# Two-layer sequence model: retention, scaled feed-forward, tanh-state scan and channel mixing

A Trainium2 kernel in Tile, and a series of changes to it. Each change is traced through the code, then its result is given.

`phase1` computes a retention layer over 16 units (8 chunks of 128 positions, two batch pairs each), splitting fp32 operands into high and low float32r parts for TensorE, and it writes `x1`, its features and the mixer weights to DRAM. `misses` records whether the feed-forward weights survive rounding to float32r, and a flag read from it selects `phase2(True)` or `phase2(False)`. `phase2` runs three units at once: the feed-forward of unit i, the layer norm, projections and scan of unit i-1, and the channel mixing of unit i-2, interleaved by `merge` according to the windows in `W2`. Each phase takes its working tiles from its own SBUF pool `p` and one PSUM pool; in `phase2` the tags `B` (3 buffers) and `C` (5) take all eight 2 KiB banks of a partition. Semaphores come from the tracked accesses of each tile, and a slot passes to the next tile of its tag once every access to the earlier one is done.

## The inputs

The reference program's inputs, by name, type and shape:

~~~text
L0_attn_X: float32 [4, 1024, 256]
L0_attn_W_Q: float32 [8, 256, 32]
L0_attn_W_K: float32 [8, 256, 32]
L0_attn_W_V: float32 [8, 256, 32]
L0_attn_W_G: float32 [256, 256]
L0_attn_W_O: float32 [256, 256]
L0_attn_gn_weight: float32 [256]
L0_attn_gn_bias: float32 [256]
L0_ffn_w1_w: float32 [1024, 256]
L0_ffn_w1_s: float32 [1024]
L0_ffn_w2_w: float32 [1024, 256]
L0_ffn_w2_s: float32 [1024]
L0_ffn_h1_w: float32 [1024, 1024]
L0_ffn_h1_s: float32 [1024]
L0_ffn_h2_w: float32 [1024, 1024]
L0_ffn_h2_s: float32 [1024]
L0_ffn_w3_w: float32 [256, 1024]
L0_ffn_w3_s: float32 [256]
L1_attn_W_k: float32 [256, 256]
L1_attn_W_v: float32 [256, 256]
L1_attn_W_q: float32 [256, 256]
L1_ffn_W_r: float32 [256, 256]
L1_ffn_W_k: float32 [256, 256]
L1_ffn_W_v: float32 [256, 256]
L1_ffn_mu_r: float32 [256]
L1_ffn_mu_k: float32 [256]
~~~

## The kernel

This version passes the check below.

~~~python
import math
from contextlib import ExitStack
import numpy as np
import concourse.bass as bass
import concourse.tile as tile
from concourse import mybir
from concourse._compat import with_exitstack
F32 = mybir.dt.float32
FPR = mybir.dt.float32r
I32 = mybir.dt.int32
AF = mybir.ActivationFunctionType
ALU = mybir.AluOpType
AX = mybir.AxisListType
PSUM = bass.MemoryType.PSUM
DRAM = bass.MemoryType.DRAM
B, L, D = 4, 1024, 256
H, E = 8, 32
HID = 1024
P = 128
NC = L // P
NU = 2 * NC
EPS = 1e-5
MAGIC = float(0x5F3759DF)
def merge(*streams):
    order = []
    for s, (steps, lo, hi) in enumerate(streams):
        n = len(steps)
        for k, f in enumerate(steps):
            order.append((lo + (hi - lo) * (k + 0.5) / n, s, k, f))
    order.sort(key=lambda t: t[:3])
    for _, _, _, f in order:
        f()
W1 = ((0.0, 1.0), (0.0, 1.0), (0.0, 1.0))
W2 = ((0.0, 1.0), (0.0, 1.0), (0.25, 1.0))
@with_exitstack
def tile_kernel(ctx: ExitStack, tc: tile.TileContext, a: dict, out: bass.AP, mode="if"):
    nc = tc.nc
    V, S, G, T = nc.vector, nc.scalar, nc.gpsimd, nc.tensor
    cp = ctx.enter_context(tc.tile_pool(name="const", bufs=1))
    dp = ctx.enter_context(tc.tile_pool(name="dram", bufs=1, space=DRAM))
    def cons(name, shape, dt=F32):
        return cp.tile(shape, dt, name=name, tag=name)
    psum = [None]
    def bank(tag, n, shape=None):
        t = psum[0].tile([P, 512], F32, name=tag, tag=tag, bufs=n)
        if shape is None:
            return t
        if len(shape) == 1:
            return t[:, : shape[0]]
        return t[:, : int(np.prod(shape))].rearrange(
            "p (a b c) -> p a b c" if len(shape) == 3 else "p (a b) -> p a b",
            **dict(zip("abc", shape)))
    ident = cons("ident", [P, P])
    nc.sync.dma_start(ident, a["ident"])
    vecs = cons("vecs", [P, 40])
    nc.sync.dma_start(vecs, a["vecs"])
    s1, s2 = vecs[:, 0:8], vecs[:, 8:16]
    hs = (vecs[:, 16:24], vecs[:, 24:32])
    gw, gb = vecs[:, 32:34], vecs[:, 34:36]
    mu = vecs[:, 36:40]
    w3s = cons("w3s", [P, D])
    nc.sync.dma_start(w3s, a["w3s"])
    onem = cons("onem", [P, 4])
    V.tensor_scalar(onem, mu, -1.0, 1.0, ALU.mult, ALU.add)
    FW = 22 * HID
    wf = cons("wf", [P, FW], FPR)
    w1v = wf[:, 0:2048].rearrange("p (k o) -> p k o", k=2)
    w2v = wf[:, 2048:4096].rearrange("p (k o) -> p k o", k=2)
    hv = [wf[:, 4096 + 8192 * j : 12288 + 8192 * j].rearrange("p (k o) -> p k o", k=8) for j in (0, 1)]
    w3v = wf[:, 20480:22528].rearrange("p (k o) -> p k o", k=8)
    NW = 22
    misses = cons("misses", [P, NW])
    wl_d = dp.tile([NW, P, 1024], FPR, name="wl_d", tag="wl_d")
    w1_d = [dp.tile([P, 2, 2, D], FPR, name=f"w1_d{i}", tag=f"w1_d{i}") for i in range(6)]
    wh_d = dp.tile([NW, P, 1024], FPR, name="wh_d", tag="wh_d")
    x1_d = [dp.tile([P, 2, D], F32, name=f"x1_d{i}", tag=f"x1_d{i}") for i in range(NU)]
    xh_d = [dp.tile([P, 2, D], FPR, name=f"xh_d{i}", tag=f"xh_d{i}") for i in range(NU)]
    xl_d = [dp.tile([P, 2, D], FPR, name=f"xl_d{i}", tag=f"xl_d{i}") for i in range(NU)]
    def rsqrt(pool, v, n, tag):
        y = pool.tile([P, n], F32, name=tag + "y", tag=tag + "y", bufs=2)
        t = pool.tile([P, n], F32, name=tag + "t", tag=tag + "t", bufs=2)
        V.tensor_scalar(y.bitcast(I32), v.bitcast(I32), -0.5, MAGIC, ALU.mult, ALU.add)
        for _ in range(3):
            V.tensor_tensor(t, y, y, ALU.mult)
            V.scalar_tensor_tensor(t, t, -0.5, v, ALU.mult, ALU.mult)
            V.scalar_tensor_tensor(y, t, 1.5, y, ALU.add, ALU.mult)
        return y
    def layernorm(pool, r, o, tag):
        st = pool.tile([P, 2, 6], F32, name=tag + "st", tag=tag + "st", bufs=2)
        mv = pool.tile([P, 2, 2], F32, name=tag + "mv", tag=tag + "mv", bufs=2)
        v = pool.tile([P, 2], F32, name=tag + "v", tag=tag + "v", bufs=2)
        for b in range(2):
            V.bn_stats(st[:, b, :], r[:, b, :])
            V.bn_aggr(mv[:, b, :], st[:, b, :])
        V.tensor_scalar(v, mv[:, :, 1], EPS, None, ALU.add)
        y = rsqrt(pool, v, 2, tag)
        V.scalar_tensor_tensor(v, mv[:, :, 0], -1.0, y, ALU.mult, ALU.mult)
        for b in range(2):
            S.activation(o[:, b, :], r[:, b, :], AF.Identity, bias=v[:, b : b + 1], scale=y[:, b : b + 1])
    def to_features(pt, x):
        for kc in range(2):
            for b in range(2):
                T.transpose(pt[:, kc, b, :], x[:, b, kc * P : (kc + 1) * P], ident)
    def split(hi, lo, src):
        S.copy(hi, src)
        V.tensor_tensor(lo, src, hi, ALU.subtract)
    def phase1():
        with ExitStack() as c1:
            p = c1.enter_context(tc.tile_pool(name="p1", bufs=1))
            psum[0] = c1.enter_context(tc.tile_pool(name="ps1", bufs=1, space=PSUM))
            def tl(name, shape, dt=F32, bufs=2):
                return p.tile(shape, dt, name=name, tag=name, bufs=bufs)
            mask = tl("mask", [P, P], bufs=1)
            nc.sync.dma_start(mask, a["mask"])
            loaded = {}
            def load(i):
                c, hb = divmod(i, 2)
                xf = tl("xf", [P, 2, D], bufs=1)
                nc.sync.dma_start(xf, a["xfeat"][i])
                if hb == 0:
                    tab = tl("tab", [P, 2, 512])
                    nc.sync.dma_start(tab, a["tab"][c])
                    loaded["tab", c] = tab
                loaded[i] = xf
            load(0)
            wvm = tl("wvm", [P, 2, H], bufs=1)
            wqh, wql = tl("wqh", [P, 2, 768], FPR, 1), tl("wql", [P, 2, 768], FPR, 1)
            goh, gol = tl("goh", [P, 2, 512], FPR, 1), tl("gol", [P, 2, 512], FPR, 1)
            for k in range(2):
                st = tl("ws", [P, 1024])[:, :768]
                nc.sync.dma_start(st, a["wqkv"][:, k])
                wv = st[:, 512:768].rearrange("p (h v) -> p h v", v=E)
                V.tensor_reduce(wvm[:, k, :], wv, AX.X, ALU.add)
                V.scalar_tensor_tensor(wv, wvm[:, k, :].unsqueeze(2).broadcast_to([P, H, E]), -1.0 / E, wv, ALU.mult, ALU.add)
                split(wqh[:, k], wql[:, k], st)
            st = tl("ws", [P, 1024]).rearrange("p (k o) -> p k o", k=2)
            nc.sync.dma_start(st, a["wgo"])
            split(goh, gol, st)
            sret = tl("sret", [P, B, 2, E], bufs=1)
            V.memset(sret, 0.0)
            qx = [tl(f"qx{j}", [P, 2, 4, P], bufs=1) for j in range(4)]
            for t in qx:
                G.memset(t, 0.0)
            def weight(j):
                ws = tl("ws", [P, 1024])
                nc.sync.dma_start(ws, a["wf"][j])
                sl = wf[:, 1024 * j : 1024 * j + 1024]
                S.copy(sl, ws)
                V.scalar_tensor_tensor(ws, ws, 1.0, sl, ALU.mult, ALU.not_equal, accum_out=misses[:, j : j + 1])
            def pair():
                return [tl(n, [P, 2, 2 * P], FPR) for n in ("fh", "fl")]
            def small(j):
                st = tl("ws", [P, 1024])[:, :512].rearrange("p (k o) -> p k o", k=2)
                nc.sync.dma_start(st, a["wl1"][j])
                h, l = pair()
                split(h, l, st)
                for w, t in enumerate((h, l)):
                    nc.sync.dma_start(w1_d[j][:, w].bitcast(F32), t.bitcast(F32))
            def steps(i):
                c, hb = divmod(i, 2)
                s = {}
                first, mid, last = [], [], []
                def a_split():
                    xf = loaded[i]
                    s["tab"] = loaded["tab", c]
                    s["xh"], s["xl"] = tl("xh", [P, 2, 2, P], FPR), tl("xl", [P, 2, 2, P], FPR)
                    xfv = xf.rearrange("p k (b n) -> p k b n", b=2)
                    split(s["xh"], s["xl"], xfv)
                    if i + 1 < NU:
                        load(i + 1)
                first.append(a_split)
                def tokmm(o, b, wh, wl, sl, xh=None, xl=None):
                    xh, xl = xh or s["xh"], xl or s["xl"]
                    k = 0
                    for kc in range(2):
                        for x_, w_ in ((xh, wh), (xl, wh), (xh, wl)):
                            T.matmul(o, x_[:, kc, b, :], w_[:, kc, sl], start=(k == 0), stop=(k == 5))
                            k += 1
                def a_qk(b):
                    def f():
                        o = bank("A", 3)
                        tokmm(o, b, wqh, wql, slice(0, 512))
                        tab = s["tab"]
                        t1 = tl("qk", [P, 512], bufs=5)
                        V.tensor_tensor(t1, o, tab[:, 0, :], ALU.mult)
                        t2 = tl("t2", [P, 512], bufs=1)
                        ov = o.rearrange("p (m t) -> p m t", t=2)
                        tv = tab[:, 1, :].rearrange("p (m t) -> p m t", t=2)
                        t2v = t2.rearrange("p (m t) -> p m t", t=2)
                        V.tensor_tensor(t2v, ov[:, :, ::-1], tv, ALU.mult)
                        V.tensor_tensor(t1, t1, t2, ALU.add)
                        s["qk", b] = t1
                    return f
                def a_v():
                    o = bank("A", 3, [2, D])
                    for b in range(2):
                        tokmm(o[:, b, :], b, wqh, wql, slice(512, 768))
                    s["v"] = tl("v", [P, 2, D])
                    S.copy(s["v"], o)
                def a_g():
                    o = bank("A", 3, [2, D])
                    for fc in range(2):
                        k = 0
                        for kc in range(2):
                            for w_, x_ in ((goh, s["xh"]), (goh, s["xl"]), (gol, s["xh"])):
                                T.matmul(o[:, fc, :], w_[:, kc, fc * P : (fc + 1) * P],
                                         x_[:, kc].rearrange("p b n -> p (b n)"), start=(k == 0), stop=(k == 5))
                                k += 1
                    s["sg"] = tl("sg", [P, 2, D], bufs=3)
                    S.activation(s["sg"], o, AF.Silu)
                def a_tr(b):
                    def f():
                        o = bank("A", 3, [2, 2, P])
                        qk = s["qk", b]
                        for w in range(2):
                            for fc in range(2):
                                T.transpose(o[:, w, fc, :], qk[:, w * D + fc * P : w * D + (fc + 1) * P], ident)
                        kt = tl("kt", [P, 2, P], bufs=3)
                        S.copy(kt, o[:, 1])
                        for h in range(4):
                            r = slice(32 * h, 32 * h + 32)
                            S.copy(qx[2 * hb + b][r, :, h, :], o[r, 0])
                        s["kt", b] = kt
                    return f
                def a_sc(b, fc):
                    def f():
                        o = bank("A2", 3)
                        T.matmul(o, s["kt", b][:, fc, :], qx[2 * hb + b][:, fc].rearrange("p h n -> p (h n)"), start=True, stop=True)
                        sc = tl("sc", [P, 4, P], bufs=3)
                        V.tensor_tensor(sc, o.rearrange("p (h n) -> p h n", h=4),
                                        mask.unsqueeze(1).broadcast_to([P, 4, P]), ALU.mult)
                        s["sc", b, fc] = sc
                    return f
                def a_av(b, fc):
                    def f():
                        if b == 0 and fc == 0:
                            s["y"] = bank("A2", 3, [2, 2, P])
                        for h in range(4):
                            r = slice(32 * h, 32 * h + 32)
                            o = s["y"][r, fc, b, :]
                            if c:
                                T.matmul(o, sret[:, 2 * hb + b, fc, :], qx[2 * hb + b][:, fc, h, :], start=True, stop=False)
                            T.matmul(o, s["v"][:, b, fc * P + 32 * h : fc * P + 32 * h + 32], s["sc", b, fc][:, h, :],
                                     start=(c == 0), stop=True)
                    return f
                def a_st():
                    if c == NC - 1:
                        return
                    o = bank("A2", 3, [2, 2, E])
                    for b in range(2):
                        for fc in range(2):
                            for h in range(4):
                                r = slice(32 * h, 32 * h + 32)
                                T.matmul(o[r, b, fc, :], s["qk", b][:, D + fc * P + 32 * h : D + fc * P + 32 * h + 32],
                                         s["v"][:, b, fc * P + 32 * h : fc * P + 32 * h + 32], start=True, stop=True)
                    sv = sret[:, 2 * hb : 2 * hb + 2]
                    V.tensor_tensor(sv, o, sv, ALU.add)
                first += [a_qk(0), a_qk(1), a_v, a_tr(0), a_g, a_tr(1)]
                for b in range(2):
                    for fc in range(2):
                        mid.append(a_sc(b, fc))
                        if b or fc:
                            q = 2 * b + fc - 1
                            mid.append(a_av(q // 2, q % 2))
                mid += [a_av(1, 1), a_st]
                def b_y():
                    yt = tl("yt", [P, 2, 2, P], bufs=1)
                    S.copy(yt, s["y"])
                    o = bank("A3", 2, [2, D])
                    s["xt"] = tl("xt", [P, 2, D])
                    nc.sync.dma_start(s["xt"], a["xtok"][i])
                    for fc in range(2):
                        for b in range(2):
                            T.transpose(o[:, b, fc * P : (fc + 1) * P], yt[:, fc, b, :], ident)
                    ysq = tl("ysq", [P, 16, E], bufs=1)
                    ov = o.rearrange("p b (h v) -> p (b h) v", v=E)
                    S.activation(ysq, ov, AF.Square)
                    ss = tl("ss", [P, 16])
                    V.tensor_reduce(ss, ysq, AX.X, ALU.add)
                    vv = tl("vv", [P, 16])
                    V.tensor_scalar(vv, ss, 1.0 / E, EPS, ALU.mult, ALU.add)
                    y = rsqrt(p, vv, 16, "rt")
                    yn = tl("yn", [P, 16, E], bufs=1)
                    V.tensor_tensor(yn, ov, y.unsqueeze(2).broadcast_to([P, 16, E]), ALU.mult)
                    s["yn"] = yn.rearrange("p (b h) v -> p b (h v)", b=2)
                def b_z():
                    o = bank("A3", 2, [2, 2, P])
                    to_features(o, s["yn"])
                    z = tl("z", [P, 2, 2, P], bufs=1)
                    for fc in range(2):
                        S.activation(z[:, fc], o[:, fc], AF.Identity, bias=gb[:, fc : fc + 1], scale=gw[:, fc : fc + 1])
                    V.tensor_tensor(z, z, s["sg"].rearrange("p f (b n) -> p f b n", b=2), ALU.mult)
                    s["zh"], s["zl"] = [t.rearrange("p k (b n) -> p k b n", b=2) for t in pair()]
                    split(s["zh"], s["zl"], z)
                def b_o():
                    o = bank("A3", 2, [2, D])
                    for b in range(2):
                        tokmm(o[:, b, :], b, goh, gol, slice(256, 512), s["zh"], s["zl"])
                    x1 = tl("x1", [P, 2, D], bufs=1)
                    V.tensor_tensor(x1, o, s["xt"], ALU.add)
                    layernorm(p, x1, x1, "l1")
                    nc.sync.dma_start(x1_d[i], x1)
                    s["x1"] = x1
                def b_t():
                    o = bank("A3", 2, [2, 2, P])
                    to_features(o, s["x1"])
                    x1h, x1l = pair()
                    split(x1h, x1l, o.rearrange("p k b n -> p k (b n)"))
                    nc.sync.dma_start(xh_d[i].bitcast(F32), x1h.bitcast(F32))
                    nc.sync.dma_start(xl_d[i].bitcast(F32), x1l.bitcast(F32))
                last += [b_y, b_z, b_o, b_t]
                return first, mid, last
            work = [lambda j=j: weight(j) for j in range(NW)] + [lambda j=j: small(j) for j in range(6)]
            st = {}
            for i in range(NU + 2):
                if i < NU:
                    st[i] = steps(i)
                extra = []
                if i >= 1:
                    extra, work = work[:2], work[2:]
                streams = [(st[k][n], *W1[n]) for n, k in ((2, i - 2), (1, i - 1), (0, i)) if 0 <= k < NU]
                merge(*streams, (extra, 0, 1))
            assert not work
    def phase2(exact):
        with ExitStack() as c2:
            p = c2.enter_context(tc.tile_pool(name=f"p2{exact}", bufs=1))
            psum[0] = c2.enter_context(tc.tile_pool(name=f"ps2{exact}", bufs=1, space=PSUM))
            def tl(name, shape, dt=F32, bufs=2):
                return p.tile(shape, dt, name=name, tag=name, bufs=bufs)
            if not exact:
                for j in range(NW):
                    ws = tl("tmp", [P, 32, 8, 8], bufs=1).rearrange("p a b c -> p (a b c)")[:, :1024]
                    nc.sync.dma_start(ws, a["wf"][j])
                    wl = tl("gh", [P, 8, 2 * P], FPR).rearrange("p a b -> p (a b)")[:, :1024]
                    V.tensor_tensor(wl, ws, wf[:, 1024 * j : 1024 * j + 1024], ALU.subtract)
                    nc.sync.dma_start(wl_d[j].bitcast(F32), wl.bitcast(F32))
                    if j < 4 or j >= 20:
                        nc.sync.dma_start(wh_d[j].bitcast(F32), wf[:, 1024 * j : 1024 * j + 1024].bitcast(F32))
            state = [None]
            carry = [tl(f"carry{h}", [P, 2, 2, 1], bufs=1) for h in range(2)]
            for t in carry:
                V.memset(t, 0.0)
            x2s = {}
            loaded = {}
            def load(i):
                xh, xl = tl("xh", [P, 2, 2 * P], FPR, 1), tl("xl", [P, 2, 2 * P], FPR, 1)
                nc.sync.dma_start(xh.bitcast(F32), xh_d[i].bitcast(F32))
                nc.sync.dma_start(xl.bitcast(F32), xl_d[i].bitcast(F32))
                loaded[i] = (xh, xl)
            slot = [0]
            def stream(parts):
                o = (0, 2048, 20480)[slot[0] % 3]
                slot[0] += 1
                views = []
                for src, j, row, nk, no in parts:
                    tv = wf[:, o : o + nk * no].rearrange("p (k o) -> p k o", k=nk)
                    o += nk * no
                    for k in range(nk):
                        q, c_ = divmod(j + k * row, 1024)
                        nc.sync.dma_start(tv[:, k, :].bitcast(F32), src[q, :, c_ : c_ + no].bitcast(F32))
                    views.append(tv)
                return views
            def ffn(i):
                steps = []
                s = {}
                def begin():
                    s["xh"], s["xl"] = loaded[i]
                    s["g", 0] = (tl("gh", [P, 8, 2 * P], FPR), tl("gl", [P, 8, 2 * P], FPR))
                def mm(o, w, wl, m, ml, xh, xl, nk):
                    n = nk * (2 if exact else 3)
                    k = 0
                    for kc in range(nk):
                        for x_ in (xh, xl):
                            T.matmul(o, w[:, kc, m * P : (m + 1) * P], x_[:, kc, :], start=(k == 0), stop=(k == n - 1))
                            k += 1
                        if not exact:
                            T.matmul(o, wl[:, kc, ml * P : (ml + 1) * P], xh[:, kc, :], start=False, stop=(k == n - 1))
                            k += 1
                def gate(fp):
                    def f():
                        if fp == 0:
                            begin()
                        g = tl("g", [P, 2, 2 * P])
                        if exact:
                            w = [(w1v, None, 2 * fp), (w2v, None, 2 * fp)]
                        else:
                            w = stream([(d, 2048 * m + 2 * P * fp, HID, 2, 2 * P) for m in range(2) for d in (wh_d, wl_d)])
                            w = [(w[0], w[1], 0), (w[2], w[3], 0)]
                        for q in range(2):
                            fo = 2 * fp + q
                            o = bank("B", 3, [2, 2 * P])
                            for m, (h_, l_, at) in enumerate(w):
                                mm(o[:, m, :], h_, l_, at + q, q, s["xh"], s["xl"], 2)
                            sl = tl("sl", [P, 2 * P])
                            S.activation(sl, o[:, 0, :], AF.Silu, scale=s1[:, fo : fo + 1])
                            V.scalar_tensor_tensor(g[:, q, :], o[:, 1, :], s2[:, fo : fo + 1], sl, ALU.mult, ALU.mult)
                        gh, gl = s["g", 0]
                        split(gh[:, 2 * fp : 2 * fp + 2, :], gl[:, 2 * fp : 2 * fp + 2, :], g)
                    return f
                steps += [gate(fp) for fp in range(4)]
                def hidden(j, fp):
                    def f():
                        if fp == 0:
                            s["g", j + 1] = (tl("gh", [P, 8, 2 * P], FPR), tl("gl", [P, 8, 2 * P], FPR))
                            if j == 0:
                                if i + 1 < NU:
                                    load(i + 1)
                                s["x1"] = tl("x1", [P, 2, D], bufs=1)
                                nc.sync.dma_start(s["x1"], x1_d[i])
                        xh, xl = s["g", j]
                        gh, gl = s["g", j + 1]
                        o = bank("B", 3, [2, 2 * P])
                        g = tl("g", [P, 2, 2 * P])
                        wl = None if exact else stream([(wl_d, 4096 + 8192 * j + 2 * P * fp, HID, 8, 2 * P)])[0]
                        for q in range(2):
                            fo = 2 * fp + q
                            mm(o[:, q, :], hv[j], wl, fo, q, xh, xl, 8)
                            S.activation(g[:, q, :], o[:, q, :], AF.Gelu, scale=hs[j][:, fo : fo + 1])
                        split(gh[:, 2 * fp : 2 * fp + 2, :], gl[:, 2 * fp : 2 * fp + 2, :], g)
                    return f
                for j in range(2):
                    steps += [hidden(j, fp) for fp in range(4)]
                def down():
                    o = bank("B", 3, [2, D])
                    xh, xl = s["g", 2]
                    n = 8 * (2 if exact else 3)
                    wh, wl = w3v, None
                    if not exact:
                        wh, wl = [stream([(d, 20480, D, 8, D)])[0] for d in (wh_d, wl_d)]
                    for b in range(2):
                        k = 0
                        bs = slice(b * P, (b + 1) * P)
                        for kc in range(8):
                            for x_, w_ in [(xh, wh), (xl, wh)] + ([] if exact else [(xh, wl)]):
                                T.matmul(o[:, b, :], x_[:, kc, bs], w_[:, kc, :], start=(k == 0), stop=(k == n - 1))
                                k += 1
                    s["o"] = o
                def ln():
                    o = s["o"]
                    r = tl("x2", [P, 2, D], bufs=3)
                    V.tensor_tensor(r, o, w3s.unsqueeze(1).broadcast_to([P, 2, D]), ALU.mult)
                    V.tensor_tensor(r, r, s["x1"], ALU.add)
                    layernorm(p, r, r, "l2")
                    s["x2"] = r
                def feat():
                    o = bank("C", 5, [2, 2, P])
                    to_features(o, s["x2"])
                    x2h, x2l = tl("x2h", [P, 2, 2, P], FPR, 1), tl("x2l", [P, 2, 2, P], FPR, 1)
                    split(x2h, x2l, o)
                    x2s[i] = (s["x2"], x2h, x2l)
                steps.append(down)
                return steps, [ln, feat]
            def mixer(i):
                c, hb = divmod(i, 2)
                s = {}
                steps, last = [], []
                def weights(j):
                    t = tl("wl1", [P, 2, 2, D], FPR)
                    nc.sync.dma_start(t.bitcast(F32), w1_d[j].bitcast(F32))
                    s["w", j] = t
                def tokmm(j, xh, xl):
                    o = bank("C", 5, [2, D])
                    w = s["w", j]
                    for b in range(2):
                        k = 0
                        for kc in range(2):
                            for x_, w_ in ((xh, 0), (xl, 0), (xh, 1)):
                                T.matmul(o[:, b, :], x_[:, kc, b, :], w[:, w_, kc, :], start=(k == 0), stop=(k == 5))
                                k += 1
                    return o
                def proj(j):
                    def f():
                        _, xh, xl = x2s[i]
                        if j == 0:
                            s["kvq"] = tl("kvq", [P, 3, 2, D], bufs=1)
                            weights(0)
                        weights(j + 1)
                        S.copy(s["kvq"][:, j], tokmm(j, xh, xl))
                    return f
                steps += [proj(j) for j in range(3)]
                def norm():
                    kvq = s["kvq"]
                    k_ = kvq[:, 0].rearrange("p b (n j) -> p (b n) j", j=8)
                    sq = tl("ta", [P, 64, 8])
                    S.activation(sq, k_, AF.Square)
                    n2 = tl("n2", [P, 64], bufs=1)
                    V.tensor_reduce(n2, sq, AX.X, ALU.add)
                    y = rsqrt(p, n2, 64, "kn")
                    V.tensor_tensor(y, y, n2, ALU.mult)
                    V.tensor_scalar(y, y, 1e-6, None, ALU.add)
                    V.reciprocal(n2, y)
                    V.tensor_tensor(k_, k_, n2.unsqueeze(2).broadcast_to([P, 64, 8]), ALU.mult)
                    s["o"] = tl("o", [P, 2, D])
                steps.append(norm)
                def scan(b):
                    def f():
                        kvq = s["kvq"]
                        kn = kvq[:, 0, b].rearrange("p (n j) -> p n j", j=8)
                        v = kvq[:, 1, b].rearrange("p (n j) -> p n j", j=8)
                        q = kvq[:, 2, b].rearrange("p (n j) -> p n j", j=8)
                        knb = kn.unsqueeze(2).broadcast_to([P, 32, 8, 8])
                        tmp = tl("tmp", [P, 32, 8, 8], bufs=1)
                        new = tl("S8", [P, 32, 8, 8])
                        old = state[0]
                        if hb == 0 and b == 0:
                            V.tensor_tensor(tmp, v.unsqueeze(3).broadcast_to([P, 32, 8, 8]), knb, ALU.mult)
                        else:
                            V.tensor_tensor(tmp, old, knb, ALU.mult)
                            rr = tl("rr", [P, 32, 8], bufs=1)
                            V.tensor_reduce(rr, tmp, AX.X, ALU.add)
                            V.tensor_tensor(rr, v, rr, ALU.subtract)
                            V.tensor_tensor(tmp, rr.unsqueeze(3).broadcast_to([P, 32, 8, 8]), knb, ALU.mult)
                            V.tensor_tensor(tmp, tmp, old, ALU.add)
                        S.activation(new, tmp, AF.Tanh)
                        state[0] = new
                        pq = tl("pq", [P, 32, 8, 8], bufs=1)
                        o = s["o"][:, b].rearrange("p (n j) -> p n j", j=8)
                        for h in range(0, 32, 8):
                            n = slice(h, h + 8)
                            G.tensor_tensor(pq[:, n], new[:, n], q[:, n].unsqueeze(2).broadcast_to([P, 8, 8, 8]), ALU.mult)
                        for h in range(0, 32, 16):
                            n = slice(h, h + 16)
                            G.tensor_tensor(pq[:, n, :, 0:4], pq[:, n, :, 0:4], pq[:, n, :, 4:8], ALU.add)
                        G.tensor_tensor(pq[:, :, :, 0:2], pq[:, :, :, 0:2], pq[:, :, :, 2:4], ALU.add)
                        G.tensor_tensor(o.unsqueeze(3), pq[:, :, :, 0:1], pq[:, :, :, 1:2], ALU.add)
                    return f
                def post():
                    o = s["o"]
                    t = tl("ta", [P, 2, D])
                    S.activation(t, o, AF.Silu)
                    V.tensor_tensor(t, t, o, ALU.mult)
                    V.tensor_tensor(o, t, x2s[i][0], ALU.add)
                    layernorm(p, o, o, "l3")
                    s["x3"] = o
                steps += [scan(0), scan(1)]
                last.append(post)
                def shift():
                    o = bank("C", 5, [2, 2, P])
                    to_features(o, s["x3"])
                    xs = tl("xs", [P, 2, 2, P + 1], bufs=1)
                    S.copy(xs[:, :, :, 1:], o)
                    G.tensor_copy(xs[:, :, :, 0:1], carry[hb])
                    G.tensor_copy(carry[hb], xs[:, :, :, P:])
                    for w in range(2):
                        t = tl("ta", [P, 2, 2, P])
                        for kc in range(2):
                            m = 2 * w + kc
                            S.activation(t[:, kc], xs[:, kc, :, 0:P], AF.Copy, scale=onem[:, m : m + 1])
                            V.scalar_tensor_tensor(t[:, kc], xs[:, kc, :, 1:], mu[:, m : m + 1], t[:, kc], ALU.mult, ALU.add)
                        h_, l_ = tl("mh", [P, 2, 2, P], FPR, 1), tl("ml", [P, 2, 2, P], FPR, 1)
                        split(h_, l_, t)
                        s["m", w] = (h_, l_)
                last.append(shift)
                def featmm(j, xh, xl):
                    o = bank("C", 5, [2, 2 * P])
                    w = s["w", j]
                    for fc in range(2):
                        k = 0
                        for kc in range(2):
                            for w_, x_ in ((0, xh), (0, xl), (1, xh)):
                                T.matmul(o[:, fc, :], w[:, w_, kc, fc * P : (fc + 1) * P],
                                         x_[:, kc].rearrange("p b n -> p (b n)"), start=(k == 0), stop=(k == 5))
                                k += 1
                    return o
                def kk():
                    weights(5)
                    o = featmm(4, *s["m", 1])
                    t = tl("ta", [P, 2, 2, P])
                    tv = t.rearrange("p k b n -> p k (b n)")
                    S.activation(tv, o, AF.Relu)
                    S.activation(tv, tv, AF.Square)
                    s["kh"], s["kl"] = tl("mh", [P, 2, 2, P], FPR, 1), tl("ml", [P, 2, 2, P], FPR, 1)
                    split(s["kh"], s["kl"], t)
                def rr():
                    weights(4)
                    o = tokmm(3, *s["m", 0])
                    s["th"] = tl("ta", [P, 2, D])
                    S.activation(s["th"], o, AF.Tanh, scale=0.5)
                def fin():
                    o = tokmm(5, s["kh"], s["kl"])
                    t, y = s["th"], s["x3"]
                    V.scalar_tensor_tensor(t, t, 1.0, o, ALU.add, ALU.mult)
                    V.scalar_tensor_tensor(y, t, 0.5, y, ALU.mult, ALU.add)
                    layernorm(p, y, y, "l4")
                    for b in range(2):
                        nc.sync.dma_start(out[2 * hb + b, c * P : (c + 1) * P, :], y[:, b, :])
                last += [rr, kk, fin]
                return steps, last
            load(0)
            ff, mx = {}, {}
            for i in range(NU + 2):
                if i < NU:
                    ff[i] = ffn(i)
                    mx[i] = mixer(i)
                streams = []
                if i >= 2:
                    streams.append((mx[i - 2][1], *W2[2]))
                if 1 <= i <= NU:
                    streams.append((ff[i - 1][1] + mx[i - 1][0], *W2[1]))
                if i < NU:
                    streams.append((ff[i][0], *W2[0]))
                merge(*streams)
    phase1()
    if mode != "if":
        phase2(mode == "exact")
        return
    with tc.tile_pool(name="flag", bufs=1) as p, tc.tile_pool(name="fps", bufs=1, space=PSUM) as q:
        tot = p.tile([P, 2], F32, name="tot")
        V.tensor_reduce(tot[:, 0:1], misses, AX.X, ALU.add)
        V.memset(tot[:, 1:2], 1.0)
        o = q.tile([P, 512], F32, name="o")
        T.matmul(o[0:1, 0:1], tot[:, 0:1], tot[:, 1:2], start=True, stop=True)
        flag = cons("flag", [1, 1], I32)
        V.tensor_copy(flag, o[0:1, 0:1])
    inexact = nc.values_load(flag[0:1, 0:1])
    with tc.If(inexact == 0) as cmp:
        phase2(True)
    with cmp.Else():
        phase2(False)
_TAB = None
def _tables():
    f = np.float32
    half = E // 2
    pos = np.arange(L, dtype=f)
    base = ((np.arange(0, E, 2, dtype=f) + f(0.4 * E)) / f(1.4 * E)).astype(f)
    inv_freq = (f(1.0) / f(10000.0) ** (np.arange(half, dtype=f) / f(half))).astype(f)
    ang = (pos[:, None] * inv_freq[None, :]).astype(f).astype(np.float64)
    scale = base.astype(np.float64)[None, :] ** (pos[:, None].astype(np.float64) / 512.0)
    gam = (f(1.0) - np.exp(np.linspace(math.log(1.0 / 32.0), math.log(1.0 / 512.0), H)).astype(f)).astype(f)
    lg = np.log(gam).astype(f).astype(np.float64)
    dec = np.exp(pos[:, None].astype(np.float64) * lg[None, :])
    cos, sin = np.cos(ang), np.sin(ang)
    tab = np.zeros((L, 2, 2, H, E))
    for w, (sc, dd) in enumerate(((scale, dec), (1.0 / scale, 1.0 / dec))):
        tab[:, 0, w] = np.repeat(cos * sc, 2, axis=-1)[:, None, :] * dd[:, :, None]
        sg = np.stack([-sin * sc, sin * sc], axis=-1).reshape(L, E)
        tab[:, 1, w] = sg[:, None, :] * dd[:, :, None]
    return np.ascontiguousarray(tab.reshape(NC, P, 2, 512).astype(f))
def _layout(i):
    g = lambda n: np.asarray(i[n])
    rows = lambda m: np.ascontiguousarray(m.reshape(-1, P, m.shape[1]).transpose(1, 0, 2))
    col = lambda v: v.reshape(-1, P).T
    x = g("L0_attn_X")
    r = {}
    xu = x.reshape(2, 2, NC, P, D).transpose(2, 0, 3, 1, 4).reshape(NU, P, 2, D)
    r["xtok"] = xu
    r["xfeat"] = xu.reshape(NU, P, 2, 2, P).transpose(0, 4, 3, 2, 1).reshape(NU, P, 2, D)
    heads = lambda w: w.transpose(1, 0, 2).reshape(D, D)
    r["wqkv"] = rows(np.concatenate([heads(g(f"L0_attn_W_{n}")) for n in "QKV"], axis=1))
    r["wgo"] = rows(np.concatenate([g("L0_attn_W_G"), g("L0_attn_W_O")], axis=1))
    r["wl1"] = np.stack([rows(g(f"L1_{n}").T) for n in ("attn_W_k", "attn_W_v", "attn_W_q", "ffn_W_r", "ffn_W_k", "ffn_W_v")])
    wf = np.concatenate([rows(g(f"L0_ffn_{n}_w").T).reshape(P, -1) for n in ("w1", "w2", "h1", "h2", "w3")], axis=1)
    r["wf"] = wf.reshape(P, 22, 1024).transpose(1, 0, 2)
    r["vecs"] = np.concatenate([col(g(n)) for n in (
        "L0_ffn_w1_s", "L0_ffn_w2_s", "L0_ffn_h1_s", "L0_ffn_h2_s", "L0_attn_gn_weight", "L0_attn_gn_bias",
        "L1_ffn_mu_r", "L1_ffn_mu_k")], axis=1)
    r["w3s"] = np.broadcast_to(g("L0_ffn_w3_s"), (P, D))
    r["ident"] = np.eye(P, dtype=np.float32)
    r["mask"] = np.triu(np.ones((P, P), dtype=np.float32))
    r["tab"] = _tables()
    return {k: np.ascontiguousarray(v) for k, v in r.items()}
def kernel(**inputs):
    import concourse.bacc as _bacc
    from concourse.bass_utils import run_bass_kernel_spmd as _run
    arrays = _layout(inputs)
    nc = _bacc.Bacc("TRN2", target_bir_lowering=False, num_devices=1)
    aps = {k: nc.dram_tensor(k, v.shape, mybir.dt.from_np(v.dtype), kind="ExternalInput").ap() for k, v in arrays.items()}
    o = nc.dram_tensor("out_0_dram", (B, L, D), F32, kind="ExternalOutput").ap()
    with tile.TileContext(nc) as tc:
        tile_kernel(tc, aps, o, mode="if")
    r = _run(nc, [arrays], core_ids=[0])
    return r.results[0]["out_0_dram"]
~~~

## The check

Each version is built for the chip and then run in the instruction-level simulator with its race detector on. The run must end, and the outputs must be finite and agree with the reference within bounds. A version can fail by a data race (a PSUM bank conflict among them), a semaphore race, a deadlock, NaN or inf, wrong values, a read of memory that it has not written, or a refusal by the build. The simulator fills memory that was never written with NaN and refuses most reads of bytes that still belong to an earlier tile. Tile gives a tile its slot at its first write; tiles of one tag take their slots in the order in which the code first writes them, while other ready work may be reordered; a deadlock over slots is found when the kernel is built.

## Change 1, to the kernel above

~~~diff
--- before.py
+++ after.py
@@ -30,6 +30,9 @@
     order.sort(key=lambda t: t[:3])
     for _, _, _, f in order:
         f()
+MAN = (False, False)
+ET = mybir.EngineType
+ENG = {ET.PE, ET.Activation, ET.DVE, ET.Pool}
 W1 = ((0.0, 1.0), (0.0, 1.0), (0.0, 1.0))
 W2 = ((0.0, 1.0), (0.0, 1.0), (0.25, 1.0))
 @with_exitstack
@@ -107,6 +110,8 @@
     def phase1():
         with ExitStack() as c1:
             p = c1.enter_context(tc.tile_pool(name="p1", bufs=1))
+            if MAN[0]:
+                c1.enter_context(tc.manual_schedule(engines=ENG))
             psum[0] = c1.enter_context(tc.tile_pool(name="ps1", bufs=1, space=PSUM))
             def tl(name, shape, dt=F32, bufs=2):
                 return p.tile(shape, dt, name=name, tag=name, bufs=bufs)
@@ -324,12 +329,14 @@
     def phase2(exact):
         with ExitStack() as c2:
             p = c2.enter_context(tc.tile_pool(name=f"p2{exact}", bufs=1))
+            if MAN[1]:
+                c2.enter_context(tc.manual_schedule(engines=ENG))
             psum[0] = c2.enter_context(tc.tile_pool(name=f"ps2{exact}", bufs=1, space=PSUM))
             def tl(name, shape, dt=F32, bufs=2):
                 return p.tile(shape, dt, name=name, tag=name, bufs=bufs)
             if not exact:
                 for j in range(NW):
-                    ws = tl("tmp", [P, 32, 8, 8], bufs=1).rearrange("p a b c -> p (a b c)")[:, :1024]
+                    ws = tl("pq", [P, 32, 8, 8], bufs=1).rearrange("p a b c -> p (a b c)")[:, :1024]
                     nc.sync.dma_start(ws, a["wf"][j])
                     wl = tl("gh", [P, 8, 2 * P], FPR).rearrange("p a b -> p (a b)")[:, :1024]
                     V.tensor_tensor(wl, ws, wf[:, 1024 * j : 1024 * j + 1024], ALU.subtract)
@@ -443,7 +450,7 @@
                     layernorm(p, r, r, "l2")
                     s["x2"] = r
                 def feat():
-                    o = bank("C", 5, [2, 2, P])
+                    o = bank("C0", 2, [2, 2, P])
                     to_features(o, s["x2"])
                     x2h, x2l = tl("x2h", [P, 2, 2, P], FPR, 1), tl("x2l", [P, 2, 2, P], FPR, 1)
                     split(x2h, x2l, o)
@@ -455,11 +462,11 @@
                 s = {}
                 steps, last = [], []
                 def weights(j):
-                    t = tl("wl1", [P, 2, 2, D], FPR)
+                    t = tl(f"w{j // 3}", [P, 2, 2, D], FPR)
                     nc.sync.dma_start(t.bitcast(F32), w1_d[j].bitcast(F32))
                     s["w", j] = t
                 def tokmm(j, xh, xl):
-                    o = bank("C", 5, [2, D])
+                    o = bank(f"C{j // 3}", 2 + j // 3, [2, D])
                     w = s["w", j]
                     for b in range(2):
                         k = 0
@@ -474,14 +481,16 @@
                         if j == 0:
                             s["kvq"] = tl("kvq", [P, 3, 2, D], bufs=1)
                             weights(0)
-                        weights(j + 1)
+                        if j < 2:
+                            weights(j + 1)
                         S.copy(s["kvq"][:, j], tokmm(j, xh, xl))
                     return f
                 steps += [proj(j) for j in range(3)]
                 def norm():
                     kvq = s["kvq"]
                     k_ = kvq[:, 0].rearrange("p b (n j) -> p (b n) j", j=8)
-                    sq = tl("ta", [P, 64, 8])
+                    s["o"] = tl("o", [P, 2, D])
+                    sq = s["o"].rearrange("p b (n j) -> p (b n) j", j=8)
                     S.activation(sq, k_, AF.Square)
                     n2 = tl("n2", [P, 64], bufs=1)
                     V.tensor_reduce(n2, sq, AX.X, ALU.add)
@@ -499,8 +508,7 @@
                         v = kvq[:, 1, b].rearrange("p (n j) -> p n j", j=8)
                         q = kvq[:, 2, b].rearrange("p (n j) -> p n j", j=8)
                         knb = kn.unsqueeze(2).broadcast_to([P, 32, 8, 8])
-                        tmp = tl("tmp", [P, 32, 8, 8], bufs=1)
-                        new = tl("S8", [P, 32, 8, 8])
+                        new = tmp = tl("S8", [P, 32, 8, 8])
                         old = state[0]
                         if hb == 0 and b == 0:
                             V.tensor_tensor(tmp, v.unsqueeze(3).broadcast_to([P, 32, 8, 8]), knb, ALU.mult)
@@ -525,6 +533,8 @@
                         G.tensor_tensor(o.unsqueeze(3), pq[:, :, :, 0:1], pq[:, :, :, 1:2], ALU.add)
                     return f
                 def post():
+                    weights(3)
+                    weights(4)
                     o = s["o"]
                     t = tl("ta", [P, 2, D])
                     S.activation(t, o, AF.Silu)
@@ -535,7 +545,7 @@
                 steps += [scan(0), scan(1)]
                 last.append(post)
                 def shift():
-                    o = bank("C", 5, [2, 2, P])
+                    o = bank("C1", 3, [2, 2, P])
                     to_features(o, s["x3"])
                     xs = tl("xs", [P, 2, 2, P + 1], bufs=1)
                     S.copy(xs[:, :, :, 1:], o)
@@ -552,7 +562,7 @@
                         s["m", w] = (h_, l_)
                 last.append(shift)
                 def featmm(j, xh, xl):
-                    o = bank("C", 5, [2, 2 * P])
+                    o = bank("C1", 3, [2, 2 * P])
                     w = s["w", j]
                     for fc in range(2):
                         k = 0
@@ -572,7 +582,6 @@
                     s["kh"], s["kl"] = tl("mh", [P, 2, 2, P], FPR, 1), tl("ml", [P, 2, 2, P], FPR, 1)
                     split(s["kh"], s["kl"], t)
                 def rr():
-                    weights(4)
                     o = tokmm(3, *s["m", 0])
                     s["th"] = tl("ta", [P, 2, D])
                     S.activation(s["th"], o, AF.Tanh, scale=0.5)
~~~

The change gives phase two's mixer weights and PSUM banks separate tags, moves some weight loads, squares keys in a tile of tag `o`, computes the scan update inside `S8`, and adds a disabled scheduling switch. Two things are to be checked: whether both `o` tiles that `norm` requests find slots while an earlier `s["x3"]` is live, and whether tags `B`, `C0` and `C1` fit PSUM together.

`norm` requests an `o` tile that `S.activation(sq, k_, AF.Square)` writes and `V.tensor_reduce(n2, sq, AX.X, ALU.add)` reads last, then a second one that `scan` writes first. The second becomes `s["x3"]` and lives until the output DMAs of `fin`, one pass of the unit loop later. When `norm` of unit u runs, `fin` of unit u-2 was written a pass earlier, so only unit u-1 holds a slot. The squares take the other, the reduction frees it, and `scan` takes it: two slots serve.

Each `bank` tile is [P, 512] F32, one bank. `B` has 3, `C0` 2 and `C1` 3, exactly the 8 banks per partition stated by the PSUM page of the Trainium skill. In SBUF, `w0` and `w1` add 8,192 bytes over `wl1`, and dropping `tmp` from `scan` and the staging loop returns 8,192. `weights(2)` follows the j = 0 product and `weights(5)` the j = 3 product, which free their slots. In `S8`, a scan's tile takes the slot of the tile before `old`, whose readers are all written earlier and need nothing from this scan, and `Tanh` rewrites the new tile in place before `G` reads it. `MAN` holds False twice, so neither scheduling context is entered.

Verdict: it passes the check.

Result: the version passed the check.

## Change 2, on top of change 1

~~~diff
--- before.py
+++ after.py
@@ -110,8 +110,6 @@
     def phase1():
         with ExitStack() as c1:
             p = c1.enter_context(tc.tile_pool(name="p1", bufs=1))
-            if MAN[0]:
-                c1.enter_context(tc.manual_schedule(engines=ENG))
             psum[0] = c1.enter_context(tc.tile_pool(name="ps1", bufs=1, space=PSUM))
             def tl(name, shape, dt=F32, bufs=2):
                 return p.tile(shape, dt, name=name, tag=name, bufs=bufs)
@@ -329,8 +327,6 @@
     def phase2(exact):
         with ExitStack() as c2:
             p = c2.enter_context(tc.tile_pool(name=f"p2{exact}", bufs=1))
-            if MAN[1]:
-                c2.enter_context(tc.manual_schedule(engines=ENG))
             psum[0] = c2.enter_context(tc.tile_pool(name=f"ps2{exact}", bufs=1, space=PSUM))
             def tl(name, shape, dt=F32, bufs=2):
                 return p.tile(shape, dt, name=name, tag=name, bufs=bufs)
@@ -499,7 +495,6 @@
                     V.tensor_scalar(y, y, 1e-6, None, ALU.add)
                     V.reciprocal(n2, y)
                     V.tensor_tensor(k_, k_, n2.unsqueeze(2).broadcast_to([P, 64, 8]), ALU.mult)
-                    s["o"] = tl("o", [P, 2, D])
                 steps.append(norm)
                 def scan(b):
                     def f():
@@ -551,7 +546,10 @@
                     S.copy(xs[:, :, :, 1:], o)
                     G.tensor_copy(xs[:, :, :, 0:1], carry[hb])
                     G.tensor_copy(carry[hb], xs[:, :, :, P:])
-                    for w in range(2):
+                    s["xs"] = xs
+                def mix(w):
+                    def f():
+                        xs = s["xs"]
                         t = tl("ta", [P, 2, 2, P])
                         for kc in range(2):
                             m = 2 * w + kc
@@ -560,6 +558,7 @@
                         h_, l_ = tl("mh", [P, 2, 2, P], FPR, 1), tl("ml", [P, 2, 2, P], FPR, 1)
                         split(h_, l_, t)
                         s["m", w] = (h_, l_)
+                    return f
                 last.append(shift)
                 def featmm(j, xh, xl):
                     o = bank("C1", 3, [2, 2 * P])
@@ -593,7 +592,7 @@
                     layernorm(p, y, y, "l4")
                     for b in range(2):
                         nc.sync.dma_start(out[2 * hb + b, c * P : (c + 1) * P, :], y[:, b, :])
-                last += [rr, kk, fin]
+                last += [mix(0), rr, mix(1), kk, fin]
                 return steps, last
             load(0)
             ff, mx = {}, {}
~~~

The change drops the disabled scheduling hooks, keeps one `o` tile for both the squares and the scan output, and splits the mixing loop of `shift` into `mix(0)` and `mix(1)` around `rr`. Two things are to be checked: whether `scan` writes `s["o"]` only after `norm` has reduced `sq`, and whether `xs` and the single `mh` and `ml` slots hold their values until their last readers.

`sq` is a view of `s["o"]`, and `V.tensor_reduce(n2, sq, AX.X, ALU.add)` reads it in `norm`. `scan` writes `s["o"]` in its last `G.tensor_tensor`, from `new`, which derives from `knb`. Those keys were multiplied by `n2`, which derives from that reduction, so the data chain alone puts the overwrite after the read, besides the tracked write-after-read. Each unit now takes one `o` tile from `norm` to `fin` in the next pass, and two slots hold the two units in flight.

`shift` writes the single `xs` tile; `mix(0)` and `mix(1)` read it, and the next unit's `shift` is a pass later. The list runs `mix(0), rr, mix(1), kk, fin`. `mix(0)` fills `mh` and `ml`, and the j = 3 product in `rr` reads them before `mix(1)` refills the slots. `featmm(4, *s["m", 1])` reads those before `kk` writes `s["kh"]` and `s["kl"]`, and `fin` reads these last. In tag `ta`, `s["th"]` holds one slot until `fin`; the other serves `mix(1)` and `kk` in turn.

Verdict: it passes the check.

Result: the version passed the check.

## Change 3, to the kernel above

~~~diff
--- before.py
+++ after.py
@@ -329,7 +329,7 @@
                 return p.tile(shape, dt, name=name, tag=name, bufs=bufs)
             if not exact:
                 for j in range(NW):
-                    ws = tl("tmp", [P, 32, 8, 8], bufs=1).rearrange("p a b c -> p (a b c)")[:, :1024]
+                    ws = tl("pq", [P, 32, 8, 8], bufs=1).rearrange("p a b c -> p (a b c)")[:, :1024]
                     nc.sync.dma_start(ws, a["wf"][j])
                     wl = tl("gh", [P, 8, 2 * P], FPR).rearrange("p a b -> p (a b)")[:, :1024]
                     V.tensor_tensor(wl, ws, wf[:, 1024 * j : 1024 * j + 1024], ALU.subtract)
@@ -443,7 +443,7 @@
                     layernorm(p, r, r, "l2")
                     s["x2"] = r
                 def feat():
-                    o = bank("C", 5, [2, 2, P])
+                    o = bank("C0", 2, [2, 2, P])
                     to_features(o, s["x2"])
                     x2h, x2l = tl("x2h", [P, 2, 2, P], FPR, 1), tl("x2l", [P, 2, 2, P], FPR, 1)
                     split(x2h, x2l, o)
~~~

The change stages the inexact path's weights in tag `pq` instead of `tmp` and puts the bank of `feat` under a two-buffer tag `C0`. Two things are to be checked: whether the single `pq` slot is released by the staging loop before `scan` writes it, and whether the banks of `B`, `C` and `C0` fit PSUM together.

In `phase2(False)` the staging loop requests `ws` 22 times under tag `pq` with one buffer. `nc.sync.dma_start(ws, a["wf"][j])` fills each tile, and the `V.tensor_tensor` with `ALU.subtract` that writes `wl` is its last reader. Load j + 1 waits for subtraction j, and the whole loop is written before the first `scan`, so the 22nd release precedes the first write of `pq` on `G`. In `phase2(True)` the line `if not exact:` skips the loop. The slot is free in both branches.

Each `bank` call requests a [P, 512] F32 tile: 512 * 4 = 2,048 bytes per partition, one whole bank. `gate`, `hidden` and `down` request `B` with 3 buffers. `tokmm`, `shift` and `featmm` still request `C` with 5, and `feat` now requests `C0` with 2. Without `offset=`, slots are shared only within a tag, so the pool entered as `psum[0]` needs 3 + 5 + 2 = 10 banks. A partition of PSUM has 8. The pool of `phase2(True)`, the first branch written, is two banks too large and cannot be placed.

Verdict: the build refuses it.

Result: the version was refused by the build.

~~~text
ValueError: Not enough space for pool "ps2True" with 20 kb per partition, max_allocated=0 in MemoryType.PSUM. There was 8 banks left
  Pool allocated at kernel.py:327
  line 670, in kernel: tile_kernel(tc, aps, o, mode="if")
~~~

## Change 4, to the kernel above

This one passes the check and is taken as given; a later change starts from it.

~~~diff
--- before.py
+++ after.py
@@ -30,6 +30,9 @@
     order.sort(key=lambda t: t[:3])
     for _, _, _, f in order:
         f()
+MAN = (False, False)
+ET = mybir.EngineType
+ENG = (ET.PE, ET.Activation, ET.DVE, ET.Pool)
 W1 = ((0.0, 1.0), (0.0, 1.0), (0.0, 1.0))
 W2 = ((0.0, 1.0), (0.0, 1.0), (0.25, 1.0))
 @with_exitstack
@@ -107,6 +110,8 @@
     def phase1():
         with ExitStack() as c1:
             p = c1.enter_context(tc.tile_pool(name="p1", bufs=1))
+            if MAN[0]:
+                c1.enter_context(tc.manual_schedule(ENG))
             psum[0] = c1.enter_context(tc.tile_pool(name="ps1", bufs=1, space=PSUM))
             def tl(name, shape, dt=F32, bufs=2):
                 return p.tile(shape, dt, name=name, tag=name, bufs=bufs)
@@ -324,6 +329,8 @@
     def phase2(exact):
         with ExitStack() as c2:
             p = c2.enter_context(tc.tile_pool(name=f"p2{exact}", bufs=1))
+            if MAN[1]:
+                c2.enter_context(tc.manual_schedule(ENG))
             psum[0] = c2.enter_context(tc.tile_pool(name=f"ps2{exact}", bufs=1, space=PSUM))
             def tl(name, shape, dt=F32, bufs=2):
                 return p.tile(shape, dt, name=name, tag=name, bufs=bufs)
~~~

## Change 5, to the kernel above

~~~diff
--- before.py
+++ after.py
@@ -443,7 +443,7 @@
                     layernorm(p, r, r, "l2")
                     s["x2"] = r
                 def feat():
-                    o = bank("C", 5, [2, 2, P])
+                    o = bank("C0", 2, [2, 2, P])
                     to_features(o, s["x2"])
                     x2h, x2l = tl("x2h", [P, 2, 2, P], FPR, 1), tl("x2l", [P, 2, 2, P], FPR, 1)
                     split(x2h, x2l, o)
@@ -455,7 +455,7 @@
                 s = {}
                 steps, last = [], []
                 def weights(j):
-                    t = tl("wl1", [P, 2, 2, D], FPR)
+                    t = tl(f"w{j // 3}", [P, 2, 2, D], FPR)
                     nc.sync.dma_start(t.bitcast(F32), w1_d[j].bitcast(F32))
                     s["w", j] = t
                 def tokmm(j, xh, xl):
~~~

The change puts the bank of `feat` under a two-buffer tag `C0` and splits the mixer weight tiles of tag `wl1` into tags `w0` and `w1`. Two things are to be checked: whether the banks of `B`, `C` and `C0` fit PSUM together, and whether each `w1` load finds a slot when `proj(2)` of one unit precedes `rr` and `kk` of the previous one.

Every `bank` tile is one 2 KiB bank. `B` asks for 3, `tokmm`, `shift` and `featmm` ask for `C` with 5, and `feat` asks for `C0` with 2: 10 banks against 8, a fault in `psum[0]`. In tag `w1`, load 3 of the next unit takes the second slot, load 4 waits for the j = 3 product in `rr`, and load 5 for the `featmm` of `kk`. Both products need only earlier loads, so these slots serve.

`w0` and `w1` take two tiles of 4,096 bytes each, 16,384 per partition. `gh` and `gl` take 32,768, `S8` 16,384, `tmp` and `pq` 16,384, `kvq` and `x2` 12,288, the other 1 and 2 KiB activation tiles 28,672, and small tags 5,600: 128,480 in `p`. The SBUF page of the Trainium skill gives about 208 KiB usable, 212,992 bytes; `cp` holds 91,968, of which `wf` is 90,112, leaving about 121,024. `p` is entered on the line before `psum[0]`, so its shortage is met first.

Verdict: the build refuses it.

Result: the version was refused by the build.

~~~text
ValueError: Not enough space for pool "p2True" with 125.46875 kb per partition, max_allocated=0 in MemoryType.SB. There was 118.03125 kb per partition left
  Pool allocated at kernel.py:326
  line 670, in kernel: tile_kernel(tc, aps, o, mode="if")
~~~

## Change 6, on top of change 1

~~~diff
--- before.py
+++ after.py
@@ -489,8 +489,7 @@
                 def norm():
                     kvq = s["kvq"]
                     k_ = kvq[:, 0].rearrange("p b (n j) -> p (b n) j", j=8)
-                    s["o"] = tl("o", [P, 2, D])
-                    sq = s["o"].rearrange("p b (n j) -> p (b n) j", j=8)
+                    sq = tl("sq", [P, 64, 8], bufs=1)
                     S.activation(sq, k_, AF.Square)
                     n2 = tl("n2", [P, 64], bufs=1)
                     V.tensor_reduce(n2, sq, AX.X, ALU.add)
~~~

The change gives the squared keys in `norm` a single-buffer tile of their own tag `sq` instead of a tile of tag `o`. Two things are to be checked: whether the one `sq` slot is released by `V.tensor_reduce` before the next unit's `norm` writes it, and whether `s["o"]` still names a tile with a free slot when `scan` first writes it.

`S.activation(sq, k_, AF.Square)` fills `sq`, and `V.tensor_reduce(n2, sq, AX.X, ALU.add)` in the same step reads it last. The next unit's `norm` is written one pass later, so the single slot is free then. The line `s["o"] = tl("o", [P, 2, D])` still ends `norm`; one `o` tile per unit lives from `scan` to `fin` in the next pass, and two slots hold the two units in flight.

What decides is the size of `p`. The new tag adds 64 * 8 * 4 = 2,048 bytes per partition. `gh` and `gl` take 32,768, `S8` 16,384, `w0` and `w1` 16,384, `pq` 8,192, `kvq` and `x2` 12,288, the other 1 and 2 KiB activation tiles 28,672, and small tags 5,600. The sum with `sq` is 122,336. The SBUF page of the Trainium skill gives about 208 KiB usable, 212,992 bytes. `cp` takes 91,968: `wf` 90,112, `w3s` 1,024, `ident` 512 and 320 of small tiles. About 121,024 bytes remain, and `p` needs over 1,300 more, so `phase2(True)` cannot be placed.

Verdict: the build refuses it.

Result: the version was refused by the build.

~~~text
ValueError: Not enough space for pool "p2True" with 119.46875 kb per partition, max_allocated=0 in MemoryType.SB. There was 118.03125 kb per partition left
  Pool allocated at kernel.py:331
  line 678, in kernel: tile_kernel(tc, aps, o, mode="if")
~~~

## Change 7, on top of change 4

This one passes the check and is taken as given; a later change starts from it.

~~~diff
--- before.py
+++ after.py
@@ -111,7 +111,7 @@
         with ExitStack() as c1:
             p = c1.enter_context(tc.tile_pool(name="p1", bufs=1))
             if MAN[0]:
-                c1.enter_context(tc.manual_schedule(ENG))
+                c1.enter_context(tc.manual_schedule(engines=ENG))
             psum[0] = c1.enter_context(tc.tile_pool(name="ps1", bufs=1, space=PSUM))
             def tl(name, shape, dt=F32, bufs=2):
                 return p.tile(shape, dt, name=name, tag=name, bufs=bufs)
@@ -330,7 +330,7 @@
         with ExitStack() as c2:
             p = c2.enter_context(tc.tile_pool(name=f"p2{exact}", bufs=1))
             if MAN[1]:
-                c2.enter_context(tc.manual_schedule(ENG))
+                c2.enter_context(tc.manual_schedule(engines=ENG))
             psum[0] = c2.enter_context(tc.tile_pool(name=f"ps2{exact}", bufs=1, space=PSUM))
             def tl(name, shape, dt=F32, bufs=2):
                 return p.tile(shape, dt, name=name, tag=name, bufs=bufs)
~~~

## Change 8, to the kernel above

~~~diff
--- before.py
+++ after.py
@@ -499,8 +499,7 @@
                         v = kvq[:, 1, b].rearrange("p (n j) -> p n j", j=8)
                         q = kvq[:, 2, b].rearrange("p (n j) -> p n j", j=8)
                         knb = kn.unsqueeze(2).broadcast_to([P, 32, 8, 8])
-                        tmp = tl("tmp", [P, 32, 8, 8], bufs=1)
-                        new = tl("S8", [P, 32, 8, 8])
+                        new = tmp = tl("S8", [P, 32, 8, 8])
                         old = state[0]
                         if hb == 0 and b == 0:
                             V.tensor_tensor(tmp, v.unsqueeze(3).broadcast_to([P, 32, 8, 8]), knb, ALU.mult)
~~~

The change removes the scan's separate `tmp` tile and computes the update in the new `S8` tile, which `Tanh` then overwrites in place. Two things are to be checked: whether the two `S8` slots suffice when the new tile is first written while `old` is still read, and whether every reader of `new` sees the values after `Tanh`.

Each `scan` requests one `S8` tile. Its first write is now `V.tensor_tensor(tmp, old, knb, ALU.mult)`, with `old` the tile of the preceding scan, or the product of `v` and `knb` when `hb` and `b` are both 0. The tile before `old` is read by its own scan's `G.tensor_tensor` into `pq` and by the preceding scan's `V.tensor_tensor(tmp, tmp, old, ALU.add)`. All of these are written earlier and need nothing from the current scan, so that slot is released, and two slots hold `old` and `new`.

Within the scan, `V.tensor_reduce(rr, tmp, AX.X, ALU.add)` reads the product before the multiply by `knb` overwrites it. `old` is added, and `S.activation(new, tmp, AF.Tanh)` reads and writes each element at one address. The readers of `new` are the `G` multiplies and, through `state[0] = new`, the next scan. Both are written after `Tanh`, and the tracked read-after-write makes them wait for it. `p` loses 8,192 bytes in `phase2(True)`; in `phase2(False)` the staging loop keeps `tmp`, so the pool there keeps its size.

Verdict: it passes the check.

Result: the version passed the check.

## Change 9, on top of change 7

~~~diff
--- before.py
+++ after.py
@@ -32,7 +32,7 @@
         f()
 MAN = (False, False)
 ET = mybir.EngineType
-ENG = (ET.PE, ET.Activation, ET.DVE, ET.Pool)
+ENG = {ET.PE, ET.Activation, ET.DVE, ET.Pool}
 W1 = ((0.0, 1.0), (0.0, 1.0), (0.0, 1.0))
 W2 = ((0.0, 1.0), (0.0, 1.0), (0.25, 1.0))
 @with_exitstack
@@ -336,7 +336,7 @@
                 return p.tile(shape, dt, name=name, tag=name, bufs=bufs)
             if not exact:
                 for j in range(NW):
-                    ws = tl("tmp", [P, 32, 8, 8], bufs=1).rearrange("p a b c -> p (a b c)")[:, :1024]
+                    ws = tl("pq", [P, 32, 8, 8], bufs=1).rearrange("p a b c -> p (a b c)")[:, :1024]
                     nc.sync.dma_start(ws, a["wf"][j])
                     wl = tl("gh", [P, 8, 2 * P], FPR).rearrange("p a b -> p (a b)")[:, :1024]
                     V.tensor_tensor(wl, ws, wf[:, 1024 * j : 1024 * j + 1024], ALU.subtract)
@@ -532,6 +532,8 @@
                         G.tensor_tensor(o.unsqueeze(3), pq[:, :, :, 0:1], pq[:, :, :, 1:2], ALU.add)
                     return f
                 def post():
+                    weights(3)
+                    weights(4)
                     o = s["o"]
                     t = tl("ta", [P, 2, D])
                     S.activation(t, o, AF.Silu)
@@ -542,7 +544,7 @@
                 steps += [scan(0), scan(1)]
                 last.append(post)
                 def shift():
-                    o = bank("C", 5, [2, 2, P])
+                    o = bank("C1", 3, [2, 2, P])
                     to_features(o, s["x3"])
                     xs = tl("xs", [P, 2, 2, P + 1], bufs=1)
                     S.copy(xs[:, :, :, 1:], o)
~~~

The change makes `ENG` a set, stages the inexact path's weights in tag `pq`, loads mixer weights 3 and 4 in `post`, and moves the bank of `shift` to a three-buffer tag `C1`. Two things are to be checked: whether the banks of `B`, `C` and `C1` fit PSUM together, and whether the two `wl1` slots can serve all loads in their written order.

Each `bank` call requests a [P, 512] F32 tile: 512 * 4 = 2,048 bytes per partition, one whole bank. `gate`, `hidden` and `down` request `B` with 3 buffers. `feat`, `tokmm` and `featmm` keep `C` with 5, and `shift` now requests `C1` with 3. Without `offset=`, slots are shared only within a tag, so moving one user out of `C` leaves its 5 banks in place, and `psum[0]` needs 3 + 5 + 3 = 11. A partition of PSUM has 8 banks.

In tag `wl1`, with v in `proj` and u in `post`, the loads are written as 0 and 1 of v, 3 and 4 of u, 2 and 3 of v, then 4 and 5 of u. The waits fall on products of the previous pass, on those with j = 0, 1, 2 and 3 of this one, each of which uses an earlier load, or on a load whose tile a later step replaces in `s`. Two slots serve. `MAN` is False in both places, so `ENG` is passed to nothing. The bank count stands alone: the PSUM pool of `phase2(True)` is three banks too large and cannot be placed.

Verdict: the build refuses it.

Result: the version was refused by the build.

~~~text
ValueError: Not enough space for pool "ps2True" with 22 kb per partition, max_allocated=0 in MemoryType.PSUM. There was 8 banks left
  Pool allocated at kernel.py:334
  line 679, in kernel: tile_kernel(tc, aps, o, mode="if")
~~~
